# A change to a kernel

A Trainium2 kernel in Tile. Each change is traced through the code before it is run; then its result is given, and at the end why.

## The inputs

From the reference program:

~~~python
kernel_name = 'mk_recurrent_d1_jaxref_r4_987214'
_drawn_inputs = setup_inputs
def setup_inputs(seed: int=0):
    np.random.seed(seed)
    _w = jnp.asarray
    def _L0_attn_setup():
        import jax, jax.numpy as jnp
        import numpy as np
        import math
        FACTOR = 1
        key = jax.random.key(seed)
        x = jax.random.normal(key, (8, 128, 1024), dtype=jnp.float32)
        return {'x': x}
    _L0_attn_in = _L0_attn_setup()
    def _L0_ffn_setup():
        import jax, jax.numpy as jnp
        import numpy as np
        LORA_SCALING = 1.0 / 2.0
        def _qlora_linear(x, wq, A, B):
            w = jnp.tile(wq, (1, 4))
            base = x @ w.T
            lora = x @ A.T @ B.T
            return base + lora * LORA_SCALING
        key = jax.random.key(seed)
        ks = jax.random.split(key, 10)
        d, h, r = (1024, 2752, 2)
        return {'x': jax.random.normal(ks[0], (16, 1, d), dtype=jnp.float32), 'w1q': jax.random.normal(ks[1], (h, d // 4), dtype=jnp.float32) * 0.02, 'a1': jax.random.normal(ks[2], (r, d), dtype=jnp.float32) * 0.02, 'b1': jax.random.normal(ks[3], (h, r), dtype=jnp.float32) * 0.02, 'w3q': jax.random.normal(ks[4], (h, d // 4), dtype=jnp.float32) * 0.02, 'a3': jax.random.normal(ks[5], (r, d), dtype=jnp.float32) * 0.02, 'b3': jax.random.normal(ks[6], (h, r), dtype=jnp.float32) * 0.02, 'w2q': jax.random.normal(ks[7], (d, h // 4), dtype=jnp.float32) * 0.02, 'a2': jax.random.normal(ks[8], (r, h), dtype=jnp.float32) * 0.02, 'b2': jax.random.normal(ks[9], (d, r), dtype=jnp.float32) * 0.02}
    _L0_ffn_in = _L0_ffn_setup()
    _d = {'L0_attn_x': _L0_attn_in['x'], 'L0_ffn_w1q': _L0_ffn_in['w1q'], 'L0_ffn_a1': _L0_ffn_in['a1'], 'L0_ffn_b1': _L0_ffn_in['b1'], 'L0_ffn_w3q': _L0_ffn_in['w3q'], 'L0_ffn_a3': _L0_ffn_in['a3'], 'L0_ffn_b3': _L0_ffn_in['b3'], 'L0_ffn_w2q': _L0_ffn_in['w2q'], 'L0_ffn_a2': _L0_ffn_in['a2'], 'L0_ffn_b2': _L0_ffn_in['b2']}
    _x0 = _d['L0_attn_x']
    _d['L0_attn_x'] = jax.random.normal(jax.random.fold_in(jax.random.key(seed), 1), (2, 2048, 1024), dtype=_x0.dtype)
    del _x0
    return _d
def setup_inputs(seed=0):
    import zlib
    import numpy as np
    out = dict(_drawn_inputs(seed))
    spreads = {}
    factors = {'L0_ffn_a1': 8.0,
     'L0_ffn_b1': 8.0,
     'L0_ffn_a3': 8.0,
     'L0_ffn_b3': 8.0,
     'L0_ffn_a2': 8.0,
     'L0_ffn_b2': 8.0}
    for name, (base, spread) in spreads.items():
        noise = np.random.default_rng([zlib.crc32(name.encode()), seed]).standard_normal(out[name].shape)
        drawn = base * np.exp(spread * noise) if base else spread * noise
        out[name] = jnp.asarray(drawn.astype(out[name].dtype))
    for name, factor in factors.items():
        out[name] = (out[name] * factor).astype(out[name].dtype)
    return out
~~~

## The kernel

This version passes the check below.

~~~python
from contextlib import ExitStack
import concourse.bass as bass
import concourse.tile as tile
from concourse import mybir
from concourse._compat import with_exitstack
from concourse.masks import make_identity
F32 = mybir.dt.float32
U32 = mybir.dt.uint32
I32 = mybir.dt.int32
AF = mybir.ActivationFunctionType
ALU = mybir.AluOpType
L = 1024
H = 2752
Q1 = L // 4
Q2 = H // 4
TOP = 6
EPS = 1e-5
P = 128
RT = 4
NR = RT * P
NC = 6
NL = 129
FULL = 5
REST = Q2 - FULL * P
QF = FULL * P
MID = 2 * FULL
STEPS = MID + 1 + RT
ROLLS = 5
LEAD = 4
@with_exitstack
def block_kernel(ctx: ExitStack, tc: tile.TileContext, x, w13t, w5t, w2t, a13, b13, a2t, tf, ti, pick, out):
    nc = tc.nc
    rows = x.shape[0]
    macros = rows // NR
    def pool(name, bufs, space=None):
        kw = {} if space is None else {"space": space}
        return ctx.enter_context(tc.tile_pool(name=name, bufs=bufs, **kw))
    const = pool("const", 1)
    p1 = pool("p1", 1)
    p2 = pool("p2", 2)
    p3 = pool("p3", 3)
    p5 = pool("p5", ROLLS)
    small = pool("small", 3)
    keep = pool("keep", 9)
    dram = pool("dram", 9, bass.MemoryType.DRAM)
    ps = pool("ps", 7, bass.MemoryType.PSUM)
    psu = pool("psu", 1, bass.MemoryType.PSUM)
    def bank(name):
        return ps.tile([P, 512], F32, tag="ps", name=name)
    ident = const.tile([P, P], F32)
    base = const.tile([P, 1], I32)
    basef = const.tile([P, 1], F32)
    mhalf = const.tile([P, 1], F32)
    tf_sb = const.tile([P, 8, P], F32)
    ti_sb = const.tile([P, 6, NL], F32)
    w13_sb = const.tile([P, FULL, 4, 2, 2, P], F32)
    w5_sb = const.tile([P, 2, 4, P], F32)
    w2_sb = const.tile([P, NC, L], F32)
    b13_sb = const.tile([P, 2 * FULL + 1, P], F32)
    a2_sb = const.tile([P, 4 * NC, 2], F32)
    a13_sb = const.tile([P, 8, 32], F32)
    pick_sb = const.tile([P, P], F32)
    b = const.tile([P, 513], F32, name="b")
    def constants():
        nc.gpsimd.memset(mhalf, -0.5)
        nc.gpsimd.memset(b[:, 512:513], 0.0)
        make_identity(nc, ident)
        nc.gpsimd.iota(base, pattern=[[0, 1]], base=0, channel_multiplier=2 * L)
    def fold_b(b, bcs):
        at = lambda first, par, n: bass.AP(b.tensor, b.offset + first, [list(b.ap[0]), [par, 2], [n, P]])
        nc.gpsimd.tensor_tensor(bcs[:, 0:2, :], at(0, 1, 2), at(512, -1, -2), ALU.subtract)
        nc.gpsimd.tensor_tensor(bcs[:, 2:4, :], at(2, -1, 2), at(510, 1, -2), ALU.add)
    def fold_a(a, yc):
        half = lambda lo: a[:, lo : lo + 256].rearrange("p (n o) -> p o n", o=2)
        nc.vector.tensor_tensor(yc[:, 0:2, :], half(0), half(256), ALU.add)
        nc.vector.tensor_tensor(yc[:, 2:4, :], half(0), half(256), ALU.subtract)
    def fold_lora(nat):
        pairs = p1.tile([P, 2, 8, 4], F32, tag="e2", name="a_pairs")
        nc.gpsimd.tensor_tensor(pairs, nat[:, 0], nat[:, 1], ALU.add)
        nc.gpsimd.memset(a13_sb, 0.0)
        whole = p1.tile([P, 8, 4], F32, tag="o2", name="a_whole")
        nc.gpsimd.tensor_tensor(whole[:, :2], pairs[:, 0, :2], pairs[:, 1, :2], ALU.add)
        nc.gpsimd.tensor_tensor(whole[:, 2:], pairs[:, 0, 2:], pairs[:, 1, 2:], ALU.subtract)
        nc.scalar.activation(a13_sb[:, :, :4], whole, AF.Copy, scale=0.125)
    class Corr:
        def __init__(self, m):
            self.m, self.x, self.scratch, self.parts, self.lag, self.w = m, {}, {}, {}, {}, None
        def load(self, r, pool=None, tag="x"):
            row = (self.m * RT + r) * P
            self.x[r] = (pool or p3).tile([P, L], F32, tag=tag, name=f"x_{self.m}_{r}")
            nc.sync.dma_start(self.x[r], x[row : row + P, :])
        def stats(self, r):
            n, xt = f"{self.m}_{r}", self.x[r]
            stats = small.tile([P, 2, 6], F32, tag="stats", name=f"stats_{n}")
            for h in range(2):
                nc.vector.bn_stats(stats[:, h, :], xt[:, h * 512 : (h + 1) * 512])
            mv = small.tile([P, 2], F32, tag="mv", name=f"mv_{n}")
            nc.vector.bn_aggr(mv, stats)
            var = small.tile([P, 1], F32, tag="var", name=f"var_{n}")
            nc.vector.tensor_scalar(var, mv[:, 1:2], EPS, None, ALU.add)
            rstd = small.tile([P, 1], F32, tag="rstd", name=f"rstd_{n}")
            nc.gpsimd.tensor_tensor(rstd, var, mhalf, ALU.pow)
            self.parts[r] = (mv, rstd)
        def norm(self, r, tags=("yc", "bcs")):
            n, xt = f"{self.m}_{r}", self.x[r]
            mv, rstd = self.parts[r]
            nc.vector.tensor_scalar(xt, xt, mv[:, 0:1], rstd, ALU.subtract, ALU.mult)
            a = p1.tile([P, 512], F32, tag="a", name=f"a_{n}")
            yc = p1.tile([P, 4, P], F32, tag=tags[0], name=f"yc_{n}")
            bcs = p1.tile([P, 4, P], F32, tag=tags[1], name=f"bcs_{n}")
            nc.vector.tensor_tensor(a, xt[:, :512], xt[:, 512:], ALU.add)
            fold_a(a, yc)
            nc.gpsimd.tensor_tensor(b[:, :512], xt[:, :512], xt[:, 512:], ALU.subtract)
            fold_b(b[:, :], bcs)
            self.parts[r] = (yc, bcs)
        def save(self, r):
            scr = dram.tile([P, 2 * L], F32, tag="scr", name=f"scr_{self.m}_{r}")
            xt = self.x.pop(r)
            nc.sync.dma_start(scr[:, :L], xt)
            nc.sync.dma_start(scr[:, L:], xt)
            self.scratch[r] = scr
        def turn(self, r):
            m = self.m
            if r == 0:
                self.yT = p2.tile([P, 2, NR], F32, tag="yT", name=f"yT_{m}")
                self.cT = p1.tile([P, 2, NR], F32, tag="cT", name=f"cT_{m}")
                self.bT = p1.tile([P, 4, NR], F32, tag="bT", name=f"bT_{m}")
            cols = slice(r * P, (r + 1) * P)
            for i, src in enumerate(self.parts.pop(r)):
                t = bank(f"t{i}_{m}_{r}")
                for k in range(4):
                    nc.tensor.transpose(t[:, k * P : (k + 1) * P], src[:, k, :], ident)
                t3 = t.rearrange("p (k n) -> p k n", k=4)
                if i == 0:
                    nc.scalar.copy(self.yT[:, :, cols], t3[:, 0:2, :])
                    nc.scalar.copy(self.cT[:, :, cols], t3[:, 2:4, :])
                else:
                    nc.scalar.copy(self.bT[:, :, cols], t3)
        def lora_sum(self):
            acc = bank(f"ua_{self.m}")
            src = [self.yT[:, k, :] for k in range(2)] + [self.cT[:, k, :] for k in range(2)]
            src += [self.bT[:, k, :] for k in range(4)]
            for half in range(2):
                for g in range(4):
                    k = 4 * half + g
                    nc.tensor.matmul(
                        acc[32 * g : 32 * g + 32, :], lhsT=a13_sb[:, k, :], rhs=src[k], start=(half == 0), stop=(half == 1)
                    )
            self.some = p1.tile([P, NR], F32, tag="us", name=f"us_{self.m}")
            nc.scalar.copy(self.some, acc)
        def lora_spread(self):
            acc = bank(f"u_{self.m}")
            nc.tensor.matmul(acc, lhsT=pick_sb, rhs=self.some, start=True, stop=True)
            self.u = p2.tile([P, NR], F32, tag="u", name=f"u_{self.m}")
            nc.scalar.copy(self.u, acc)
        def power(self, g):
            m = self.m
            src = (self.yT, self.cT, self.bT[:, 0:2, :], self.bT[:, 2:4, :])[g]
            e, o = bank(f"fe_{m}_{g}"), bank(f"fo_{m}_{g}")
            nc.tensor.matmul(e, lhsT=tf_sb[:, 2 * g, :], rhs=src[:, 0, :], start=True, stop=True)
            nc.tensor.matmul(o, lhsT=tf_sb[:, 2 * g + 1, :], rhs=src[:, 1, :], start=True, stop=True)
            if g == 0:
                self.pwy = p1.tile([P, 2, NR], F32, tag="pwy", name=f"pwy_{m}")
                to = self.pwy
            else:
                to = src
            ec = p1.tile([P, NR], F32, tag="ec", name=f"ec_{m}_{g}")
            e2 = p1.tile([P, NR], F32, tag="e2", name=f"e2_{m}_{g}")
            o2 = p1.tile([P, NR], F32, tag="o2", name=f"o2_{m}_{g}")
            nc.scalar.copy(ec, e)
            nc.scalar.activation(e2, e, AF.Square)
            nc.scalar.activation(o2, o, AF.Square)
            nc.vector.tensor_tensor(to[:, 1, :], ec, o, ALU.mult)
            nc.gpsimd.tensor_tensor(to[:, 0, :], e2, o2, ALU.add)
            if g == 3:
                nc.gpsimd.tensor_tensor(self.bT[:, 0:2, :], self.bT[:, 0:2, :], to, ALU.add)
        def lags(self, r):
            n = f"{self.m}_{r}"
            cols = slice(r * P, (r + 1) * P)
            pw = [t[:, k, cols] for t in (self.pwy, self.cT, self.bT) for k in range(2)]
            even, odd = bank(f"e_{n}"), bank(f"o_{n}")
            for acc, parts in ((odd, (2,)), (even, (0, 1))):
                for par in range(2):
                    for g in parts:
                        k = 2 * g + 1 - par
                        nc.tensor.matmul(
                            acc[:, par * NL : (par + 1) * NL], lhsT=pw[k], rhs=ti_sb[:, k, :],
                            start=(g == parts[0]), stop=(g == parts[-1]),
                        )
            oc = p1.tile([P, 2 * NL], F32, tag="oc", name=f"oc_{n}")
            nc.scalar.copy(oc, odd[:, : 2 * NL])
            corr = p1.tile([P, L], F32, tag="corr", name=f"corr_{n}")
            lag_at = lambda first, par, step, count: bass.AP(
                corr.tensor, corr.offset + first, [list(corr.ap[0]), [par, 2], [step, count]]
            )
            by_par = lambda t, count: t.rearrange("p (o n) -> p o n", o=2)[:, :, :count]
            nc.vector.tensor_tensor(
                lag_at(1, -1, 2, P), by_par(even[:, : 2 * NL], P), by_par(oc, P), ALU.add
            )
            nc.vector.tensor_tensor(
                lag_at(511, 1, -2, P), by_par(even[:, : 2 * NL], P), by_par(oc, P), ALU.subtract
            )
            nc.vector.tensor_tensor(corr[:, 256:257], even[:, 2 * NL - 1 : 2 * NL], oc[:, 2 * NL - 1 : 2 * NL], ALU.add)
            nc.scalar.copy(corr[:, 513:], bass.AP(corr.tensor, corr.offset + 511, [list(corr.ap[0]), [-1, 511]]))
            return corr
        def search(self, r, corr):
            n = f"{self.m}_{r}"
            if r == 0:
                self.top = small.tile([P, RT, 8], F32, tag="top", name=f"top_{self.m}")
            nc.vector.max(self.top[:, r, :], corr)
            where = small.tile([P, 8], U32, tag="where", name=f"where_{n}")
            nc.vector.max_index(where, self.top[:, r, :], corr)
            lag = keep.tile([P, 8], U32, tag="lag", name=f"lag_{n}")
            nc.vector.tensor_scalar(lag, where, float(L - 1), basef, ALU.min, ALU.add)
            self.lag[r] = lag
        def weights(self):
            m, top = self.m, self.top
            e = small.tile([P, RT, TOP], F32, tag="e", name=f"e6_{m}")
            total = small.tile([P, RT], F32, tag="total", name=f"total_{m}")
            first = bass.AP(top.tensor, top.offset, [list(top.ap[0]), [8, RT], [0, TOP]])
            nc.vector.tensor_tensor(e, top[:, :, :TOP], first, ALU.subtract)
            nc.scalar.activation(e, e, AF.Exp)
            nc.vector.reduce_sum(total, e, mybir.AxisListType.X)
            nc.vector.reciprocal(total, total)
            self.w = small.tile([P, RT, TOP], F32, tag="w", name=f"w_{m}")
            each = bass.AP(total.tensor, total.offset, [list(total.ap[0]), [1, RT], [0, TOP]])
            nc.vector.tensor_tensor(self.w, e, each, ALU.mult)
    class Gathers:
        def __init__(self):
            self.ready, self.flying, self.s = [], [], {}
        def add(self, st, r):
            self.ready += [(st, r, k) for k in range(TOP)]
        def begin(self):
            while self.ready and len(self.flying) < LEAD:
                st, r, k = self.ready.pop(0)
                g = p5.tile([P, L], F32, tag="roll", name=f"roll_{st.m}_{r}_{k}")
                nc.gpsimd.indirect_dma_start(
                    out=g, out_offset=None, in_=st.scratch[r].rearrange("p (n o) -> (p n) o", o=1),
                    in_offset=bass.IndirectOffsetOnAxis(ap=st.lag[r][:, k : k + 1], axis=0),
                )
                self.flying.append((st, r, k, g))
        def sum(self, count):
            for _ in range(count):
                if not self.flying:
                    self.begin()
                st, r, k, g = self.flying.pop(0)
                w = st.w[:, r, k : k + 1]
                if k == 0:
                    s = self.s[st.m, r] = p3.tile([P, L], F32, tag="s", name=f"s_{st.m}_{r}")
                    nc.scalar.activation(s, g, AF.Copy, scale=w)
                else:
                    s = self.s[st.m, r]
                    nc.vector.scalar_tensor_tensor(s, g, w, s, ALU.mult, ALU.add)
    class Ffn:
        def __init__(self, m, st):
            self.m, self.st = m, st
            self.zf = [p1.tile([P, NR], F32, tag=f"zf{c}", name=f"zf_{m}_{c}") for c in range(NC)]
            self.u2 = psu.tile([P, NR], F32, tag="u2", name=f"u2_{m}")
            self.zs, self.late = {}, []
        def lora_mm(self, acc, at, q):
            nc.tensor.matmul(acc, lhsT=b13_sb[at, q, :], rhs=self.st.u[at, :], start=False, stop=True)
        def a2(self, c, zs, rows):
            for j, z in enumerate(zs):
                nc.tensor.matmul(
                    self.u2[32 * j : 32 * j + 2, :], lhsT=a2_sb[:rows, 4 * c + j, :], rhs=z[:rows, :],
                    start=(c == 0), stop=(c == FULL),
                )
        def flush(self):
            while self.late:
                self.late.pop(0)()
        def up(self, c, pair, mid):
            accs = []
            for jj in range(2):
                j = 2 * pair + jj
                for wi in range(2):
                    acc = bank(f"gu_{self.m}_{c}_{j}_{wi}")
                    for k in range(2):
                        nc.tensor.matmul(
                            acc, lhsT=w13_sb[:, c, j, wi, k, :], rhs=self.st.yT[:, k, :], start=(k == 0), stop=False
                        )
                    accs.append(acc)
                if jj == 0:
                    self.flush()
                    mid()
            for i, acc in enumerate(accs):
                self.lora_mm(acc, slice(32 * i, 32 * i + 4), 2 * c + pair)
            zs = self.zs.setdefault(c, [])
            for jj in range(2):
                z = p5.tile([P, NR], F32, tag="z", name=f"z_{self.m}_{c}_{2 * pair + jj}")
                nc.scalar.activation(z, accs[2 * jj], AF.Silu)
                nc.vector.tensor_tensor(z, z, accs[2 * jj + 1], ALU.mult)
                zs.append(z)
            zf = self.zf[c]
            if pair == 0:
                nc.gpsimd.tensor_tensor(zf, zs[0], zs[1], ALU.add)
            else:
                nc.gpsimd.tensor_tensor(zf, zf, zs[2], ALU.add)
                nc.gpsimd.tensor_tensor(zf, zf, zs[3], ALU.add)
                self.late.append(lambda: self.a2(c, zs, P))
        def up_rest(self, mid):
            accs = []
            for j in range(4):
                acc = bank(f"gu_{self.m}_{FULL}_{j}")
                for k in range(2):
                    nc.tensor.matmul(acc, lhsT=w5_sb[:, k, j, :], rhs=self.st.yT[:, k, :], start=(k == 0), stop=False)
                accs.append(acc)
                if j == 1:
                    self.flush()
                    mid()
            for j, acc in enumerate(accs):
                self.lora_mm(acc, slice(32 * j, 32 * j + 4), 2 * FULL)
            zs = self.zs[FULL] = []
            for j, acc in enumerate(accs):
                z = p5.tile([P, NR], F32, tag="z", name=f"z_{self.m}_{FULL}_{j}")
                nc.scalar.activation(z[:64, :], acc[:64, :], AF.Silu)
                nc.vector.tensor_tensor(z[:64, :], z[:64, :], acc[64:, :], ALU.mult)
                zs.append(z)
            self.late.append(lambda: self.a2(FULL, zs, 64))
            last = self.zf[FULL]
            nc.gpsimd.tensor_tensor(last[:64, :], zs[0][:64, :], zs[1][:64, :], ALU.add)
            nc.gpsimd.tensor_tensor(last[:64, :], last[:64, :], zs[2][:64, :], ALU.add)
            nc.vector.tensor_tensor(last[:64, :], last[:64, :], zs[3][:64, :], ALU.add)
        def lora_mid(self):
            self.flush()
            last = self.zf[FULL]
            for j in range(4):
                nc.vector.scalar_tensor_tensor(
                    last[0:2, :], self.u2[32 * j : 32 * j + 2, :], 0.5, last[0:2, :], ALU.mult, ALU.add
                )
            nc.scalar.copy(last[64:, :], last[:64, :])
        def down(self, r, mid):
            row = (self.m * RT + r) * P
            xs = []
            for d in range(2):
                xt = p2.tile([P, 512], F32, tag="x2", name=f"x2_{self.m}_{r}_{d}")
                nc.sync.dma_start(xt, x[row : row + P, d * 512 : (d + 1) * 512])
                xs.append(xt)
            accs = [bank(f"y_{self.m}_{r}_{d}") for d in range(2)]
            rc = slice(r * P, (r + 1) * P)
            for d, acc in enumerate(accs):
                for c in range(FULL):
                    nc.tensor.matmul(
                        acc, lhsT=self.zf[c][:, rc], rhs=w2_sb[:, c, d * 512 : (d + 1) * 512], start=(c == 0), stop=False
                    )
                if d == 0:
                    if r == 0:
                        self.lora_mid()
                    mid()
            for d, acc in enumerate(accs):
                at = slice(64 * d, 64 * d + 64)
                nc.tensor.matmul(
                    acc, lhsT=self.zf[FULL][at, rc], rhs=w2_sb[at, FULL, d * 512 : (d + 1) * 512], start=False, stop=True
                )
            return accs, xs
        def out(self, r, accs, xs, s):
            row = (self.m * RT + r) * P
            last = self.m == macros - 1 and r == RT - 1
            for d in range(2):
                cols = slice(d * 512, (d + 1) * 512)
                g = p2.tile([P, 512], F32, tag="g", name=f"g_{self.m}_{r}_{d}")
                nc.scalar.activation(g, accs[d], AF.Silu)
                nc.vector.tensor_tensor(g, s[:, cols], g, ALU.mult)
                (nc.vector if last else nc.gpsimd).tensor_tensor(g, g, xs[d], ALU.add)
                nc.sync.dma_start(out[row : row + P, cols], g)
    def plan(m, st, nxt, after, gathers):
        pre, mid, end = ([[] for _ in range(STEPS)] for _ in range(3))
        sums = [1] + [2] * 7 + [1] * 3 + [0, 3, 3, 0]
        first = m == 0
        if first:
            pre[1] += [lambda: st.power(0), lambda: st.power(1)]
            mid[1] += [lambda: st.power(2), lambda: st.power(3)]
            for r in range(RT):
                look(st, r, mid[2 + r], mid[2 + r], gathers)
            end[1 + RT].append(st.weights)
            sums = [0] * 6 + [3] * 6 + [3, 3, 0]
        if nxt is not None:
            if first:
                loads, stats, norms, turns = (2, 3, 4, 5), (3, 4, 5, 6), (4, 5, 6, 7), (6, 7, 8, 9)
                tags = (("yc", "bcs"), ("e2", "o2")) * 2
            else:
                loads, stats, norms, turns = (None, None, 1, 3), (None, 1, 3, 5), (0, 2, 4, 6), (2, 4, 6, 8)
                tags = (("yc", "bcs"),) * RT
            for r in range(RT):
                if loads[r] is not None:
                    pre[loads[r]].append(lambda r=r: nxt.load(r))
                if stats[r] is not None:
                    end[stats[r]].append(lambda r=r: nxt.stats(r))
                end[norms[r]].append(lambda r=r: (nxt.norm(r, tags[r]), nxt.save(r)))
                pre[turns[r]].append(lambda r=r: nxt.turn(r))
            mid[8 + first].append(nxt.lora_sum)
            (mid[9] if first else pre[9]).append(lambda: nxt.power(0))
            (pre[10] if first else mid[9]).extend([nxt.lora_spread, lambda: nxt.power(1)])
            (mid[10] if first else pre[10]).append(lambda: nxt.power(2))
            (pre[11] if first else mid[10]).append(lambda: nxt.power(3))
            for r in range(RT):
                look(nxt, r, mid[MID + 1 + r], end[MID + 1 + r], gathers)
            end[STEPS - 1].append(nxt.weights)
        if after is not None:
            pre[MID + 2].append(lambda: after.load(0))
            pre[MID + 4].append(lambda: after.load(1))
            end[MID + 4].append(lambda: after.stats(0))
        return pre, mid, end, sums
    def look(st, r, at, then, gathers):
        box = []
        at.append(lambda: box.append(st.lags(r)))
        then.append(lambda: (st.search(r, box.pop()), gathers.add(st, r)))
    with tc.manual_schedule():
        corrs = [Corr(m) for m in range(macros)] + [None, None]
        gathers = Gathers()
        st = corrs[0]
        st.load(0)
        nat = p1.tile([P, 2, 2, 8, 4], F32, tag="pwy", name="a_nat")
        nc.sync.dma_start(nat, a13)
        st.load(1)
        st.load(2)
        st.load(3, p3, "s")
        nc.sync.dma_start(pick_sb, pick)
        nc.sync.dma_start(w13_sb[:, 0], w13t[:, 0])
        nc.sync.dma_start(b13_sb, b13)
        nc.sync.dma_start(tf_sb, tf)
        nc.sync.dma_start(a2_sb, a2t)
        nc.sync.dma_start(w13_sb[:, 1], w13t[:, 1])
        nc.sync.dma_start(ti_sb, ti)
        for c in range(2, FULL):
            nc.sync.dma_start(w13_sb[:, c], w13t[:, c])
        constants()
        st.stats(0)
        st.stats(1)
        st.norm(0)
        st.stats(2)
        st.norm(1, ("zf0", "zf1"))
        st.turn(0)
        st.stats(3)
        fold_lora(nat)
        st.norm(2, ("zf2", "zf3"))
        st.turn(1)
        st.norm(3, ("zf4", "zf5"))
        st.turn(2)
        st.turn(3)
        nc.vector.tensor_copy(basef, base)
        for r in range(RT):
            st.save(r)
        nc.sync.dma_start(w5_sb, w5t)
        nc.sync.dma_start(w2_sb, w2t)
        st.lora_sum()
        for m in range(macros):
            ffn = Ffn(m, corrs[m])
            pre, mid, end, sums = plan(m, corrs[m], corrs[m + 1], corrs[m + 2], gathers)
            if m == 0:
                mid[0].append(st.lora_spread)
            for p in range(STEPS):
                for f in pre[p]:
                    f()
                gathers.begin()
                middle = lambda p=p: [f() for f in mid[p]]
                if p < MID:
                    ffn.up(p // 2, p % 2, middle)
                elif p == MID:
                    ffn.up_rest(middle)
                else:
                    r = p - MID - 1
                    accs, xs = ffn.down(r, middle)
                    ffn.out(r, accs, xs, gathers.s.pop((m, r)))
                gathers.sum(sums[p])
                for f in end[p]:
                    f()
def _tables():
    import numpy as np
    def wave(f, t):
        return np.exp(-2j * np.pi * (np.outer(t, f) % L) / L)
    n, j, k = np.arange(P), np.arange(64), np.arange(65)
    blocks = []
    for par in range(2):
        w = wave(4 * k, 2 * n + par)
        real = w.real.copy()
        if par:
            real[:, 64] = w.imag[:, 64]
        blocks.append(np.concatenate([real, w.imag[:, 1:64]], 1))
    for par in range(2):
        w = wave(4 * j + 2, 2 * n + par)
        blocks.append(np.concatenate([w.real, w.imag], 1))
    odd = 2 * n + 1
    blocks += [wave(odd, 2 * n + par).real for par in range(2)]
    last = wave(odd, 2 * n + 2).imag
    last[-1] *= 0.5
    blocks += [last, wave(odd, 2 * n + 1).imag]
    weight = np.full(65, 4.0)
    weight[[0, 64]] = 2.0
    fy, wy = np.concatenate([4 * k, 4 * k[1:64]]), np.concatenate([weight, weight[1:64]])
    dy = np.where(fy == 256, 0.0, np.where(fy == 0, 4.0, 8.0))
    fc = np.tile(4 * j + 2, 2)
    back = []
    for f, even, cross in ((fy, wy, dy), (fc, 4.0, 8.0), (odd, 4.0, 8.0)):
        for lags, scale in ((2 * np.arange(NL), even), (2 * np.arange(NL) + 1, cross)):
            back.append((scale / L * wave(f, lags).real).T)
    return np.stack(blocks, 1).astype(np.float32), np.ascontiguousarray(np.stack(back, 1).astype(np.float32))
def kernel(**inputs):
    import numpy as np
    import concourse.bacc as bacc
    from concourse.bass_utils import run_bass_kernel_spmd
    f32 = np.float32
    v = {k[3:] if k == "L0_attn_x" else k[7:]: np.asarray(a) for k, a in inputs.items()}
    xin = np.ascontiguousarray(inputs["L0_attn_x"])
    w13 = np.stack([v[k].reshape(4, Q2, P, 2)[:, :QF].reshape(4, FULL, P, P, 2) for k in ("w1q", "w3q")])
    w13 = np.ascontiguousarray(w13.transpose(4, 2, 1, 0, 5, 3))
    w5 = np.zeros((P, 2, 4, P), f32)
    for name, to in (("w1q", 2), ("w3q", 66)):
        w5[..., to : to + REST] = v[name].reshape(4, Q2, P, 2)[:, QF:].transpose(2, 3, 0, 1)
    w2t = np.zeros((P, NC, L), f32)
    w2t[:, :FULL] = v["w2q"].T[:QF].reshape(FULL, P, L).transpose(1, 0, 2)
    for to in (0, 64):
        w2t[to : to + 2, FULL] = v["b2"].T
        w2t[to + 2 : to + 2 + REST, FULL] = v["w2q"].T[QF:]
    a13 = np.zeros((P, 4, 8, 4), f32)
    both = np.concatenate([v["a1"], v["a3"]]).T
    n = np.arange(P)
    for par in range(2):
        k, at = 2 * n + par, (2 * n + 2, 2 * n + 1)[par]
        for part in (par, 2 + par):
            for i, t in enumerate((k, k + 256, k + 512, k + 768)):
                a13[:, 2 * (i % 2) + i // 2, part] = both[t]
        for i, t in enumerate((k, k + 512, -k, 512 - k)):
            a13[:, 2 * (i % 2) + i // 2, 4 + par] = both[t % L]
        for i, t in enumerate((at, at + 512, 512 - at, -at)):
            a13[:, 2 * (i % 2) + i // 2, 6 + par] = both[t % L]
    a13[-1, [1, 3], 6] = 0
    a13 = a13.reshape(P, 2, 2, 8, 4).transpose(0, 2, 1, 3, 4).copy()
    pick = np.zeros((P, P), f32)
    b13 = np.zeros((P, 2 * FULL + 1, P), f32)
    a2t = np.zeros((P, 4 * NC, 2), f32)
    b1, b3 = (v[k].T.reshape(2, 4, Q2) for k in ("b1", "b3"))
    for i in range(4):
        at = 32 * i
        for g in range(4):
            pick[32 * g + np.arange(4), 32 * i + np.arange(4)] = 1.0
        own, b = ((at, b1), (at + 2, b3))[i % 2]
        for q in range(2 * FULL):
            c, j = q // 2, 2 * (q % 2) + i // 2
            b13[own : own + 2, q] = b[:, j, c * P : (c + 1) * P]
        b13[at : at + 2, 2 * FULL, 2 : 2 + REST] = b1[:, i, QF:]
        b13[at + 2 : at + 4, 2 * FULL, 66 : 66 + REST] = b3[:, i, QF:]
    a2 = v["a2"].T.reshape(4, Q2, 2)
    for j in range(4):
        for c in range(FULL):
            a2t[:, 4 * c + j] = a2[j, c * P : (c + 1) * P]
        a2t[2 : 2 + REST, 4 * FULL + j] = a2[j, QF:]
    tf, ti = _tables()
    arrays = {
        "x": xin.reshape(-1, L), "w13t": w13, "w5t": w5, "w2t": w2t,
        "a13": a13, "b13": b13, "a2t": a2t, "tf": tf, "ti": ti, "pick": pick,
    }
    nc = bacc.Bacc("TRN2", target_bir_lowering=False, num_devices=1)
    args = [nc.dram_tensor(f"in_{k}", a.shape, F32, kind="ExternalInput").ap() for k, a in arrays.items()]
    args.append(nc.dram_tensor("out_0", arrays["x"].shape, F32, kind="ExternalOutput").ap())
    with tile.TileContext(nc) as tc:
        block_kernel(tc, *args)
    r = run_bass_kernel_spmd(nc, [{f"in_{k}": a for k, a in arrays.items()}], core_ids=[0])
    return r.results[0]["out_0"].reshape(xin.shape)
~~~

## The check

Each version is built for the chip and then run in the instruction-level simulator with its race detector on. The run must end, and the outputs must be finite and agree with the reference within bounds. A version can fail by a data race, a semaphore race, a deadlock, NaN or inf, wrong values, a read of memory that it has not written, or a refusal by the build. The simulator fills memory that was never written with NaN and refuses most reads of bytes that still belong to an earlier tile. Tile gives a tile its slot at its first write; tiles of one tag take their slots in the order in which the code first writes them, while other ready work may be reordered; a deadlock over slots is found when the kernel is built.

## Change 1, to the kernel above

~~~diff
--- before.py
+++ after.py
@@ -28,7 +28,7 @@
 ROLLS = 5
 LEAD = 4
 @with_exitstack
-def block_kernel(ctx: ExitStack, tc: tile.TileContext, x, w13t, w5t, w2t, a13, b13, a2t, tf, ti, pick, out):
+def block_kernel(ctx: ExitStack, tc: tile.TileContext, x, w13t, w0t, w5t, w2t, a13, b13, b5, a2t, tf, ti, pick, out):
     nc = tc.nc
     rows = x.shape[0]
     macros = rows // NR
@@ -43,26 +43,33 @@
     small = pool("small", 3)
     keep = pool("keep", 9)
     dram = pool("dram", 9, bass.MemoryType.DRAM)
-    ps = pool("ps", 7, bass.MemoryType.PSUM)
+    ps = pool("ps", 2, bass.MemoryType.PSUM)
+    psf = pool("psf", 5, bass.MemoryType.PSUM)
     psu = pool("psu", 1, bass.MemoryType.PSUM)
     def bank(name):
         return ps.tile([P, 512], F32, tag="ps", name=name)
+    def full(name):
+        return psf.tile([P, 512], F32, tag="psf", name=name)
     ident = const.tile([P, P], F32)
     base = const.tile([P, 1], I32)
     basef = const.tile([P, 1], F32)
     mhalf = const.tile([P, 1], F32)
     tf_sb = const.tile([P, 8, P], F32)
     ti_sb = const.tile([P, 6, NL], F32)
-    w13_sb = const.tile([P, FULL, 4, 2, 2, P], F32)
+    w13_sb = const.tile([P, FULL, 8, 2, P], F32)
     w5_sb = const.tile([P, 2, 4, P], F32)
     w2_sb = const.tile([P, NC, L], F32)
-    b13_sb = const.tile([P, 2 * FULL + 1, P], F32)
+    b5_sb = const.tile([P, P], F32)
+    b13_sb = const.tile([P, FULL, 8], F32)
     a2_sb = const.tile([P, 4 * NC, 2], F32)
     a13_sb = const.tile([P, 8, 32], F32)
     pick_sb = const.tile([P, P], F32)
+    minus = const.tile([P, 1], F32)
     b = const.tile([P, 513], F32, name="b")
     def constants():
         nc.gpsimd.memset(mhalf, -0.5)
+        nc.gpsimd.memset(minus, -1.0)
+        nc.gpsimd.memset(minus[0:1, :], 0.0)
         nc.gpsimd.memset(b[:, 512:513], 0.0)
         make_identity(nc, ident)
         nc.gpsimd.iota(base, pattern=[[0, 1]], base=0, channel_multiplier=2 * L)
@@ -70,9 +77,12 @@
         at = lambda first, par, n: bass.AP(b.tensor, b.offset + first, [list(b.ap[0]), [par, 2], [n, P]])
         nc.gpsimd.tensor_tensor(bcs[:, 0:2, :], at(0, 1, 2), at(512, -1, -2), ALU.subtract)
         nc.gpsimd.tensor_tensor(bcs[:, 2:4, :], at(2, -1, 2), at(510, 1, -2), ALU.add)
-    def fold_a(a, yc):
+    def lessen(w, w0):
+        nc.vector.scalar_tensor_tensor(w(0), w0, minus, w(0), ALU.mult, ALU.add)
+        nc.gpsimd.tensor_tensor(w(1), w(1), w0, ALU.subtract)
+    def fold_a(a, yc, rest):
         half = lambda lo: a[:, lo : lo + 256].rearrange("p (n o) -> p o n", o=2)
-        nc.vector.tensor_tensor(yc[:, 0:2, :], half(0), half(256), ALU.add)
+        nc.vector.scalar_tensor_tensor(yc[:, 0:2, :], half(0), rest, half(256), ALU.subtract, ALU.add)
         nc.vector.tensor_tensor(yc[:, 2:4, :], half(0), half(256), ALU.subtract)
     def fold_lora(nat):
         pairs = p1.tile([P, 2, 8, 4], F32, tag="e2", name="a_pairs")
@@ -100,16 +110,20 @@
             nc.vector.tensor_scalar(var, mv[:, 1:2], EPS, None, ALU.add)
             rstd = small.tile([P, 1], F32, tag="rstd", name=f"rstd_{n}")
             nc.gpsimd.tensor_tensor(rstd, var, mhalf, ALU.pow)
-            self.parts[r] = (mv, rstd)
+            shift = small.tile([P, 1], F32, tag="shift", name=f"shift_{n}")
+            nc.gpsimd.tensor_scalar(shift, mv[:, 0:1], rstd, -1.0, ALU.mult, ALU.mult)
+            self.parts[r] = (shift, rstd)
         def norm(self, r, tags=("yc", "bcs")):
             n, xt = f"{self.m}_{r}", self.x[r]
-            mv, rstd = self.parts[r]
-            nc.vector.tensor_scalar(xt, xt, mv[:, 0:1], rstd, ALU.subtract, ALU.mult)
+            shift, rstd = self.parts[r]
+            rest = small.tile([P, 1], F32, tag="rest", name=f"rest_{n}")
+            nc.scalar.activation(xt, xt, AF.Identity, bias=shift, scale=rstd, accum_out=rest)
+            nc.gpsimd.tensor_scalar(rest, rest, 1.0 / Q1, None, ALU.mult)
             a = p1.tile([P, 512], F32, tag="a", name=f"a_{n}")
             yc = p1.tile([P, 4, P], F32, tag=tags[0], name=f"yc_{n}")
             bcs = p1.tile([P, 4, P], F32, tag=tags[1], name=f"bcs_{n}")
             nc.vector.tensor_tensor(a, xt[:, :512], xt[:, 512:], ALU.add)
-            fold_a(a, yc)
+            fold_a(a, yc, rest)
             nc.gpsimd.tensor_tensor(b[:, :512], xt[:, :512], xt[:, 512:], ALU.subtract)
             fold_b(b[:, :], bcs)
             self.parts[r] = (yc, bcs)
@@ -151,9 +165,21 @@
         def lora_spread(self):
             acc = bank(f"u_{self.m}")
             nc.tensor.matmul(acc, lhsT=pick_sb, rhs=self.some, start=True, stop=True)
-            self.u = p2.tile([P, NR], F32, tag="u", name=f"u_{self.m}")
+            self.u = p1.tile([P, NR], F32, tag="u", name=f"u_{self.m}")
             nc.scalar.copy(self.u, acc)
-        def power(self, g):
+        def lora_rows(self):
+            rows = dram.tile([4, NR], F32, tag="rows", name=f"rows_{self.m}")
+            nc.sync.dma_start(rows, self.u[0:4, :])
+            self.yU = p1.tile([P, NR], F32, tag="yU", name=f"yU_{self.m}")
+            nc.sync.dma_start(self.yU[1:, :], self.yT[1:, 0, :])
+            nc.sync.dma_start(self.yU[0:1, :], self.u[2:3, :])
+            nc.sync.dma_start(self.yT[0:1, 0, :], self.u[0:1, :])
+            self.second = p1.tile([P, 2, NR], F32, tag="second", name=f"second_{self.m}")
+            for i in range(2):
+                nc.sync.dma_start(
+                    self.second[:, i, :], bass.AP(rows.tensor, rows.offset + (2 * i + 1) * NR, [[0, P], [1, NR]])
+                )
+        def power(self, g, bank=bank):
             m = self.m
             src = (self.yT, self.cT, self.bT[:, 0:2, :], self.bT[:, 2:4, :])[g]
             e, o = bank(f"fe_{m}_{g}"), bank(f"fo_{m}_{g}")
@@ -254,11 +280,19 @@
     class Ffn:
         def __init__(self, m, st):
             self.m, self.st = m, st
-            self.zf = [p1.tile([P, NR], F32, tag=f"zf{c}", name=f"zf_{m}_{c}") for c in range(NC)]
-            self.u2 = psu.tile([P, NR], F32, tag="u2", name=f"u2_{m}")
-            self.zs, self.late = {}, []
-        def lora_mm(self, acc, at, q):
-            nc.tensor.matmul(acc, lhsT=b13_sb[at, q, :], rhs=self.st.u[at, :], start=False, stop=True)
+            self.zs, self.late, self.accs = {}, [], {}
+        def start(self):
+            self.zf = [p1.tile([P, NR], F32, tag=f"zf{c}", name=f"zf_{self.m}_{c}") for c in range(NC)]
+            self.u2 = psu.tile([P, NR], F32, tag="u2", name=f"u2_{self.m}")
+        def seed(self, i, which=(0, 1)):
+            if i >= 4 * FULL:
+                return
+            c, j = divmod(i, 4)
+            for wi in which:
+                acc = full(f"gu_{self.m}_{c}_{j}_{wi}")
+                q = 2 * j + wi
+                nc.scalar.activation(acc, self.st.second[:, wi, :], AF.Copy, scale=b13_sb[:, c, q : q + 1])
+                self.accs.setdefault(i, []).append(acc)
         def a2(self, c, zs, rows):
             for j, z in enumerate(zs):
                 nc.tensor.matmul(
@@ -268,47 +302,47 @@
         def flush(self):
             while self.late:
                 self.late.pop(0)()
-        def up(self, c, pair, mid):
-            accs = []
+        def up(self, c, pair, mid, half):
+            zs, zf, st = self.zs.setdefault(c, []), self.zf[c], self.st
             for jj in range(2):
                 j = 2 * pair + jj
-                for wi in range(2):
-                    acc = bank(f"gu_{self.m}_{c}_{j}_{wi}")
+                accs = self.accs.pop(4 * c + j)
+                for wi, acc in enumerate(accs):
                     for k in range(2):
+                        y = (st.yT[:, 0, :], st.yU)[wi] if k == 0 else st.yT[:, 1, :]
                         nc.tensor.matmul(
-                            acc, lhsT=w13_sb[:, c, j, wi, k, :], rhs=self.st.yT[:, k, :], start=(k == 0), stop=False
+                            acc, lhsT=w13_sb[:, c, 2 * j + wi, k, :], rhs=y, start=False, stop=(k == 1),
+                            skip_group_check=True,
                         )
-                    accs.append(acc)
+                z = p5.tile([P, NR], F32, tag="z", name=f"z_{self.m}_{c}_{j}")
+                nc.scalar.activation(z, accs[0], AF.Silu)
+                self.seed(4 * c + j + 2)
+                nc.vector.tensor_tensor(z, z, accs[1], ALU.mult)
+                zs.append(z)
+                if j == 1:
+                    nc.gpsimd.tensor_tensor(zf, zs[0], zs[1], ALU.add)
+                elif j > 1:
+                    nc.gpsimd.tensor_tensor(zf, zf, z, ALU.add)
                 if jj == 0:
                     self.flush()
                     mid()
-            for i, acc in enumerate(accs):
-                self.lora_mm(acc, slice(32 * i, 32 * i + 4), 2 * c + pair)
-            zs = self.zs.setdefault(c, [])
-            for jj in range(2):
-                z = p5.tile([P, NR], F32, tag="z", name=f"z_{self.m}_{c}_{2 * pair + jj}")
-                nc.scalar.activation(z, accs[2 * jj], AF.Silu)
-                nc.vector.tensor_tensor(z, z, accs[2 * jj + 1], ALU.mult)
-                zs.append(z)
-            zf = self.zf[c]
-            if pair == 0:
-                nc.gpsimd.tensor_tensor(zf, zs[0], zs[1], ALU.add)
-            else:
-                nc.gpsimd.tensor_tensor(zf, zf, zs[2], ALU.add)
-                nc.gpsimd.tensor_tensor(zf, zf, zs[3], ALU.add)
+                    half()
+            if pair == 1:
                 self.late.append(lambda: self.a2(c, zs, P))
-        def up_rest(self, mid):
+        def up_rest(self, mid, half):
             accs = []
             for j in range(4):
-                acc = bank(f"gu_{self.m}_{FULL}_{j}")
+                acc = full(f"gu_{self.m}_{FULL}_{j}")
                 for k in range(2):
                     nc.tensor.matmul(acc, lhsT=w5_sb[:, k, j, :], rhs=self.st.yT[:, k, :], start=(k == 0), stop=False)
                 accs.append(acc)
                 if j == 1:
                     self.flush()
                     mid()
+                    half()
             for j, acc in enumerate(accs):
-                self.lora_mm(acc, slice(32 * j, 32 * j + 4), 2 * FULL)
+                at = slice(32 * j, 32 * j + 4)
+                nc.tensor.matmul(acc, lhsT=b5_sb[at, :], rhs=self.st.u[at, :], start=False, stop=True)
             zs = self.zs[FULL] = []
             for j, acc in enumerate(accs):
                 z = p5.tile([P, NR], F32, tag="z", name=f"z_{self.m}_{FULL}_{j}")
@@ -328,14 +362,14 @@
                     last[0:2, :], self.u2[32 * j : 32 * j + 2, :], 0.5, last[0:2, :], ALU.mult, ALU.add
                 )
             nc.scalar.copy(last[64:, :], last[:64, :])
-        def down(self, r, mid):
+        def down(self, r, mid, half):
             row = (self.m * RT + r) * P
             xs = []
             for d in range(2):
                 xt = p2.tile([P, 512], F32, tag="x2", name=f"x2_{self.m}_{r}_{d}")
                 nc.sync.dma_start(xt, x[row : row + P, d * 512 : (d + 1) * 512])
                 xs.append(xt)
-            accs = [bank(f"y_{self.m}_{r}_{d}") for d in range(2)]
+            accs = [full(f"y_{self.m}_{r}_{d}") for d in range(2)]
             rc = slice(r * P, (r + 1) * P)
             for d, acc in enumerate(accs):
                 for c in range(FULL):
@@ -346,6 +380,7 @@
                     if r == 0:
                         self.lora_mid()
                     mid()
+                    half()
             for d, acc in enumerate(accs):
                 at = slice(64 * d, 64 * d + 64)
                 nc.tensor.matmul(
@@ -362,20 +397,27 @@
                 nc.vector.tensor_tensor(g, s[:, cols], g, ALU.mult)
                 (nc.vector if last else nc.gpsimd).tensor_tensor(g, g, xs[d], ALU.add)
                 nc.sync.dma_start(out[row : row + P, cols], g)
-    def plan(m, st, nxt, after, gathers):
-        pre, mid, end = ([[] for _ in range(STEPS)] for _ in range(3))
-        sums = [1] + [2] * 7 + [1] * 3 + [0, 3, 3, 0]
+    def plan(m, st, nxt, after, gathers, ffn_next):
+        pre, mid, half, end = ([[] for _ in range(STEPS)] for _ in range(4))
         first = m == 0
+        sums = [(1, 0)] * 7 + [(1, 2)] * 3 + [(1, 1), (0, 0), (2, 1), (2, 1), (0, 0)]
+        sums[8] = (2, 2)
+        sums[10] = (0, 0)
+        sums[9] = (2, 2)
         if first:
-            pre[1] += [lambda: st.power(0), lambda: st.power(1)]
-            mid[1] += [lambda: st.power(2), lambda: st.power(3)]
             for r in range(RT):
-                look(st, r, mid[2 + r], mid[2 + r], gathers)
-            end[1 + RT].append(st.weights)
-            sums = [0] * 6 + [3] * 6 + [3, 3, 0]
+                look(st, r, mid[1 + r], end[1 + r], gathers)
+            end[RT].append(st.weights)
+            sums = [(0, 0)] * 5 + [(1, 0)] * 2 + [(1, 1)] + [(2, 2)] * 2 + [(2, 1), (2, 1), (2, 1), (2, 1), (0, 0)]
+            for c in range(1, FULL):
+                if c > 1:
+                    pre[c - 2].append(lambda c=c: load_first(c))
+                end[c - 1].append(lambda c=c: lessen_part(c))
+            pre[FULL - 2].append(lambda: load_first(FULL))
+            end[FULL - 1].append(lambda: lessen_part(FULL))
         if nxt is not None:
             if first:
-                loads, stats, norms, turns = (2, 3, 4, 5), (3, 4, 5, 6), (4, 5, 6, 7), (6, 7, 8, 9)
+                loads, stats, norms, turns = (1, 2, 4, 5), (3, 4, 5, 6), (4, 5, 6, 7), (6, 7, 8, 9)
                 tags = (("yc", "bcs"), ("e2", "o2")) * 2
             else:
                 loads, stats, norms, turns = (None, None, 1, 3), (None, 1, 3, 5), (0, 2, 4, 6), (2, 4, 6, 8)
@@ -389,23 +431,44 @@
                 pre[turns[r]].append(lambda r=r: nxt.turn(r))
             mid[8 + first].append(nxt.lora_sum)
             (mid[9] if first else pre[9]).append(lambda: nxt.power(0))
-            (pre[10] if first else mid[9]).extend([nxt.lora_spread, lambda: nxt.power(1)])
+            (pre[10] if first else mid[9]).append(lambda: nxt.power(1))
             (mid[10] if first else pre[10]).append(lambda: nxt.power(2))
             (pre[11] if first else mid[10]).append(lambda: nxt.power(3))
+            (mid[11] if first else pre[11]).extend([nxt.lora_spread, nxt.lora_rows])
+            if first:
+                ats, thens = (mid[12], pre[13], mid[13], mid[14]), (end[12], mid[13], end[13], end[14])
+            else:
+                ats, thens = mid[MID + 1 :], end[MID + 1 :]
             for r in range(RT):
-                look(nxt, r, mid[MID + 1 + r], end[MID + 1 + r], gathers)
+                look(nxt, r, ats[r], thens[r], gathers)
             end[STEPS - 1].append(nxt.weights)
+            mid[STEPS - 1].append(lambda: (ffn_next.seed(0), ffn_next.seed(1, (0,))))
+            end[STEPS - 1].insert(0, lambda: ffn_next.seed(1, (1,)))
         if after is not None:
             pre[MID + 2].append(lambda: after.load(0))
             pre[MID + 4].append(lambda: after.load(1))
             end[MID + 4].append(lambda: after.stats(0))
-        return pre, mid, end, sums
+        return pre, mid, half, end, sums
     def look(st, r, at, then, gathers):
         box = []
         at.append(lambda: box.append(st.lags(r)))
         then.append(lambda: (st.search(r, box.pop()), gathers.add(st, r)))
+    first_times = {}
+    def load_first(c):
+        w0 = first_times[c] = p3.tile([P, 8, P], F32, tag="s", name=f"w0_{c}")
+        if c < FULL:
+            nc.sync.dma_start(w0, bass.AP(w0t.tensor, w0t.offset + c * 8 * P, [[0, P], [P, 8], [1, P]]))
+        else:
+            nc.sync.dma_start(w0[:, :4, :], bass.AP(w0t.tensor, w0t.offset + c * 8 * P, [[0, P], [P, 4], [1, P]]))
+    def lessen_part(c):
+        w0 = first_times.pop(c)
+        if c < FULL:
+            lessen(lambda k: w13_sb[:, c, :, k, :], w0)
+        else:
+            lessen(lambda k: w5_sb[:, k, :, :], w0[:, :4, :])
     with tc.manual_schedule():
         corrs = [Corr(m) for m in range(macros)] + [None, None]
+        ffns = [Ffn(m, corrs[m]) for m in range(macros)] + [None]
         gathers = Gathers()
         st = corrs[0]
         st.load(0)
@@ -415,14 +478,15 @@
         st.load(2)
         st.load(3, p3, "s")
         nc.sync.dma_start(pick_sb, pick)
+        nc.sync.dma_start(tf_sb, tf)
         nc.sync.dma_start(w13_sb[:, 0], w13t[:, 0])
+        load_first(0)
         nc.sync.dma_start(b13_sb, b13)
-        nc.sync.dma_start(tf_sb, tf)
+        nc.sync.dma_start(w13_sb[:, 1], w13t[:, 1])
+        load_first(1)
+        nc.sync.dma_start(ti_sb, ti)
         nc.sync.dma_start(a2_sb, a2t)
-        nc.sync.dma_start(w13_sb[:, 1], w13t[:, 1])
-        nc.sync.dma_start(ti_sb, ti)
-        for c in range(2, FULL):
-            nc.sync.dma_start(w13_sb[:, c], w13t[:, c])
+        nc.sync.dma_start(b5_sb, b5)
         constants()
         st.stats(0)
         st.stats(1)
@@ -438,30 +502,43 @@
         st.turn(2)
         st.turn(3)
         nc.vector.tensor_copy(basef, base)
+        lessen_part(0)
+        st.lora_sum()
+        st.power(0, full)
+        st.lora_spread()
+        st.lora_rows()
+        for g in range(1, 4):
+            st.power(g, full)
         for r in range(RT):
             st.save(r)
+        for c in range(2, FULL):
+            nc.sync.dma_start(w13_sb[:, c], w13t[:, c])
         nc.sync.dma_start(w5_sb, w5t)
         nc.sync.dma_start(w2_sb, w2t)
-        st.lora_sum()
+        ffns[0].seed(0)
+        ffns[0].seed(1)
         for m in range(macros):
-            ffn = Ffn(m, corrs[m])
-            pre, mid, end, sums = plan(m, corrs[m], corrs[m + 1], corrs[m + 2], gathers)
-            if m == 0:
-                mid[0].append(st.lora_spread)
+            ffn = ffns[m]
+            ffn.start()
+            pre, mid, half, end, sums = plan(m, corrs[m], corrs[m + 1], corrs[m + 2], gathers, ffns[m + 1])
             for p in range(STEPS):
                 for f in pre[p]:
                     f()
                 gathers.begin()
                 middle = lambda p=p: [f() for f in mid[p]]
+                def others(p=p):
+                    gathers.sum(sums[p][0])
+                    for f in half[p]:
+                        f()
                 if p < MID:
-                    ffn.up(p // 2, p % 2, middle)
+                    ffn.up(p // 2, p % 2, middle, others)
                 elif p == MID:
-                    ffn.up_rest(middle)
+                    ffn.up_rest(middle, others)
                 else:
                     r = p - MID - 1
-                    accs, xs = ffn.down(r, middle)
+                    accs, xs = ffn.down(r, middle, others)
                     ffn.out(r, accs, xs, gathers.s.pop((m, r)))
-                gathers.sum(sums[p])
+                gathers.sum(sums[p][1])
                 for f in end[p]:
                     f()
 def _tables():
@@ -502,10 +579,18 @@
     v = {k[3:] if k == "L0_attn_x" else k[7:]: np.asarray(a) for k, a in inputs.items()}
     xin = np.ascontiguousarray(inputs["L0_attn_x"])
     w13 = np.stack([v[k].reshape(4, Q2, P, 2)[:, :QF].reshape(4, FULL, P, P, 2) for k in ("w1q", "w3q")])
-    w13 = np.ascontiguousarray(w13.transpose(4, 2, 1, 0, 5, 3))
+    w13 = np.ascontiguousarray(w13.transpose(4, 2, 1, 0, 5, 3)).reshape(P, FULL, 8, 2, P)
+    w0 = np.zeros((FULL + 1, 8, P), f32)
+    w0[:FULL] = w13[0, :, :, 0]
+    b = np.stack([v[k].reshape(4, Q2, 2)[:, :QF].reshape(4, FULL, P, 2) for k in ("b1", "b3")])
+    b = b.transpose(4, 2, 1, 0, 3).reshape(2, FULL, 8, P)
+    w13[0, :, :, 0] = b[0]
+    b13 = np.ascontiguousarray(b[1].transpose(2, 0, 1))
     w5 = np.zeros((P, 2, 4, P), f32)
     for name, to in (("w1q", 2), ("w3q", 66)):
         w5[..., to : to + REST] = v[name].reshape(4, Q2, P, 2)[:, QF:].transpose(2, 3, 0, 1)
+    w0[FULL, :4] = w5[0, 0]
+    w5[0, 0] = 0
     w2t = np.zeros((P, NC, L), f32)
     w2t[:, :FULL] = v["w2q"].T[:QF].reshape(FULL, P, L).transpose(1, 0, 2)
     for to in (0, 64):
@@ -526,19 +611,15 @@
     a13[-1, [1, 3], 6] = 0
     a13 = a13.reshape(P, 2, 2, 8, 4).transpose(0, 2, 1, 3, 4).copy()
     pick = np.zeros((P, P), f32)
-    b13 = np.zeros((P, 2 * FULL + 1, P), f32)
+    b5 = np.zeros((P, P), f32)
     a2t = np.zeros((P, 4 * NC, 2), f32)
     b1, b3 = (v[k].T.reshape(2, 4, Q2) for k in ("b1", "b3"))
     for i in range(4):
         at = 32 * i
         for g in range(4):
             pick[32 * g + np.arange(4), 32 * i + np.arange(4)] = 1.0
-        own, b = ((at, b1), (at + 2, b3))[i % 2]
-        for q in range(2 * FULL):
-            c, j = q // 2, 2 * (q % 2) + i // 2
-            b13[own : own + 2, q] = b[:, j, c * P : (c + 1) * P]
-        b13[at : at + 2, 2 * FULL, 2 : 2 + REST] = b1[:, i, QF:]
-        b13[at + 2 : at + 4, 2 * FULL, 66 : 66 + REST] = b3[:, i, QF:]
+        b5[at : at + 2, 2 : 2 + REST] = b1[:, i, QF:]
+        b5[at + 2 : at + 4, 66 : 66 + REST] = b3[:, i, QF:]
     a2 = v["a2"].T.reshape(4, Q2, 2)
     for j in range(4):
         for c in range(FULL):
@@ -546,8 +627,8 @@
         a2t[2 : 2 + REST, 4 * FULL + j] = a2[j, QF:]
     tf, ti = _tables()
     arrays = {
-        "x": xin.reshape(-1, L), "w13t": w13, "w5t": w5, "w2t": w2t,
-        "a13": a13, "b13": b13, "a2t": a2t, "tf": tf, "ti": ti, "pick": pick,
+        "x": xin.reshape(-1, L), "w13t": w13, "w0t": w0, "w5t": w5, "w2t": w2t,
+        "a13": a13, "b13": b13, "b5": b5, "a2t": a2t, "tf": tf, "ti": ti, "pick": pick,
     }
     nc = bacc.Bacc("TRN2", target_bir_lowering=False, num_devices=1)
     args = [nc.dram_tensor(f"in_{k}", a.shape, F32, kind="ExternalInput").ap() for k, a in arrays.items()]
~~~

### Trace

1. The hunks, in order.
- Signature: new inputs `w0t` and `b5`.
- PSUM: `ps` goes from 7 to 2 banks, new `psf` has 5, `psu` stays 1.
- Constants: `w13_sb` becomes [P,5,8,2,P], `b13_sb` [P,5,8]; `b5_sb` and `minus` are new.
- `lessen` is new and `fold_a` takes `rest`; `stats` makes `shift`; `norm` moves to ScalarE with `accum_out=rest`.
- `u` moves from p2 to p1; `lora_rows` adds DRAM `rows`, `yU`, `second`, and overwrites row 0 of `yT`; `power` takes a bank function.
- `Ffn`: `start` and `seed`; `up` accumulates on seeds; `up_rest` and `down` use `full`.
- `plan`: new sums, lags, loads and `half`; `load_first`/`lessen_part` use tag `s`.
- Setup order and main loop change; the host re-lays `w13`, `w0`, `b13`, `w5`, `b5`.

2. Space. PSUM is 2+5+1 = 8 banks. In SBUF per partition, `b13_sb` falls from 5632 to 160 bytes, `b5_sb` adds 512 and `u` loses 2048; `yU` adds 2048 and `second` 4096. The net is -864 plus seven small columns (`minus`, three `shift`, three `rest`), so no growth of note.

3. Algebra of row 0. Does dropping y[0] keep the product? `rest` is sum(xn)/256, and `fold_a` subtracts it once from each of the 256 outputs, so y sums to zero up to rounding and w·y = sum over t>=1 of (w_t - w_0)y_t. `lessen` computes `w0 * minus + w(0)` with minus -1, but 0 on partition 0, and `w(1) - w0`. Partition 0 of parity 0 keeps the host value: `b[0]` in w13, zero in w5. It holds.

4. LoRA indices. `pick` gives u rows 0..3 as a1_0, a1_1, a3_0, a3_1. `yT[0:1,0]` gets row 0, `yU[0:1]` row 2. `second[:, i]` reads `rows` at (2i+1)*512, rows 1 and 3. The host `b` is transposed to [r, c, j, wi, h], so index 2j+wi matches both `q = 2 * j + wi` and the w13 axis. `b13` is `b[1]` as [h,c,8], a scale per output partition. In chunk 5 row 0 of w5 is zero and all LoRA comes from `b5` with four rows of u. Columns 2..49 and 66..113 match w5.

5. Is the old row 0 of yT needed later? `lora_sum` and `power(0)` read it. Setup calls lora_sum, power(0), lora_spread, lora_rows. For the first next block, mid[9] has lora_sum then power(0), and lora_rows is in mid[11]; later blocks use mid[8], pre[9], pre[11]. `lags` reads pwy, cT and bT. Closed.

6. New SBUF lifetimes. The next `u`, `yU` and `second` are written at p=11. The current `second` was last read by seed(19) in i=17 (p=8), `yU` at p=9, `u` in up_rest at p=10. One slot each is enough. yU rows 1..127 and row 0 are both written before use.

7. Does accumulation happen on the seeds? ScalarE writes `acc`, then matmuls have `start=False`. By the Trainium skill's PSUM page, ScalarE does not touch the written bits; a nonzero seed survives only where the bit is set, otherwise it is overwritten. Before the first seed, four `power(g, full)` calls write eight full [128,512] tiles with start=True through five slots. If slots rotate, all five banks have every bit set. Afterwards every opening writer of a `psf` bank with start=True (up_rest with M=128, down with M=128) covers all 128 partitions and 512 columns, and seeded matmuls leave the bits set. So seeds stay valid across blocks. The remaining doubt is whether the eight tiles touched all five banks; the slot chooser is not printed.

8. Deadlock in `psf`, by hand. Setup seeds 0 and 1: slots A,B,C,D. At i=0 matmuls run on A,B and Silu reads A; seed(2) takes E and A. Live: B,C,D,E,A, five. At i=1 Silu reads C; seed(3) takes B (freed by the VectorE multiply of i=0) and C. Middle and i=17 behave alike; i=18 and 19 seed nothing. up_rest opens four. At p=14 the d=0 accumulator, three seeds from mid, then the d=1 accumulator make five, r=2's pair having been read in `out`. The fourth seed at end[14] follows the Silus. Each wait is on an earlier instruction.

9. Is two `ps` banks enough? `turn` opens two, `power` two, `lags` odd and even, lora one; each is drained in its own call. Order is by code, so waits point backwards. Closed.

10. Tag `z`, five slots. up(c+1, 0) writes its first z before `flush()`: four old plus one is five. The sixth comes after a2 of the old four. up_rest flushes at j=1, before its z tiles.

11. Tag `s`, three slots: x_0_3, w0_0, w0_1. lessen_part(0) precedes load_first(2) in pre[0]. Later loads at pre[1], pre[2], pre[3] follow lessen at end[0], end[1], end[2]; the last lessen is end[4], before s_0_0 at p=5. w13 chunk c is lessened at end[c-1], read at p=2c; w5 at end[4], read at p=10.

12. Sums. First block: 1+1+2+4+4+3+3+3+3 = 24. Before out(0) 17 are done, with s_0..s_2 live; the 19th comes at p=12 after out(0). Others: 7+3+4+4+0+0+3+3 = 24; s_3 opens at p=12 too. Weights are ready at end[4] for p=5, and at end[14] for the next block.

13. Lags in the first block: pre[13] holds lags(1); mid[13] runs search(1) and then lags(2), by append order. `corr` has one slot and search(0) is at end[12]. Closed.

14. Operands. Activation takes [P,1] bias and scale and an accumulator output per the Trainium skill's ScalarE page; `shift` and `rstd` come from stats, and `rest` has its writer there. GpSimd additions touch only SBUF. Seeds are fp32 into PSUM, as the write rule asks. The broadcast reads of w0t stay in 6*8*128; chunk 5 reads and uses four rows only. DMA destinations name each element once.

15. Rounding: x*rstd - mean*rstd and the weight differences shift results by fp32 rounding only; closely ranked lags may swap, with almost equal weights. No large error follows.

16. Weighing. No certain fault appears. The riskiest access is the matmul with `start=False` over a ScalarE seed, closed by the four `st.power(..., full)` calls provided the slots rotate. The forecast is a pass, with wrong values as the residue.

Verdict before the run: it passes the check (chance of passing: 80 in 100).

### Result

The version passed the check. It also gave the right result on a Trainium2 chip.

## Why change 1 passed

A near version deadlocked:

~~~text
DeadlockException: Deadlock detected!
Tile corr_1_2_1274 (needed by I-1275, InstTensorTensor from kernel.py::223) is waiting for a slot of tag 'corr' of pool 'p1' (bufs=1); all of that tag's slots are held by corr_1_1_1236.
Tile e_1_3_1334 (needed by I-1338, InstMatmult from kernel.py::212) is waiting for a slot of tag 'ps' of pool 'ps' (bufs=2); all of that tag's slots are held by e_1_2_1264, o_1_3_1335.
If the tiles on a line above must be live at the same time, raise bufs= for their tag or give some of them another tag.
  line 636, in kernel: with tile.TileContext(nc) as tc:
~~~

From that version to this one:

~~~diff
--- before.py
+++ after.py
@@ -437,5 +437,5 @@
             (mid[11] if first else pre[11]).extend([nxt.lora_spread, nxt.lora_rows])
             if first:
-                ats, thens = (mid[12], pre[13], mid[13], mid[14]), (end[12], half[13], end[13], end[14])
+                ats, thens = (mid[12], pre[13], mid[13], mid[14]), (end[12], mid[13], end[13], end[14])
             else:
                 ats, thens = mid[MID + 1 :], end[MID + 1 :]
~~~

The tight place is the single `corr` slot while the first block prepares the next. `lags(r)` writes `corr`, and only `search(r)`, by `nc.vector.max_index`, makes its last read. The passing tuple gives r=1 `pre[13]` and `mid[13]`, and r=2 `mid[13]`. `look` appends r=1's search to `mid[13]` before r=2's lags, so `corr_1_1` is finished with before `corr_1_2` is first written.

The near version put that search in `half[13]`. `others` runs after `middle`, so lags(2) came before search(1) in code. The message shows it: `corr_1_2_1274`, needed by the InstTensorTensor I-1275, waits while `corr_1_1_1236` holds the only slot. The search that would free it stands behind that write, under `tc.manual_schedule()`.

The second line follows. `e_1_2_1264` stays held, likely because its VectorE readers include the blocked write into `corr`. `o_1_3_1335` has the other `ps` bank, so `e_1_3_1334` cannot start.

The rule comes from the code and the message: with bufs=1 under `tc.manual_schedule()`, when the old tile's last reader and the new tile's first write are on one engine, the reader must precede the write in code.

The nonzero ScalarE seeds rest on the Trainium skill's PSUM page: they survive only where written bits are set. The eight `power(g, full)` tiles set them before the first seed.

The trace in hindsight. Step 13 decided the risk that the near version shows: search(1), then lags(2), in `mid[13]`, with one `corr` slot. Step 9 called each `ps` tile "drained in its own call"; that holds, but the drain of `even` writes `corr`, so it depends on step 13, a link not drawn.

Recounted: -864 bytes, eight power tiles, five live `psf` banks, and 24 sums in each block with 17 before `out(0)` in the first all agree. Step 7 rested on the slot chooser, which is not printed, and step 15 on an estimate of rounding. The simulator pass settles both for the check; the right result on the chip speaks for the tested inputs there.

To carry over. When a one-slot tile's producer and consumer are moved between hook lists, expand the lists into call order and check that the old tile's last reader comes before the next tile's first write. Then check which PSUM tiles are drained only through that write.
